# A change to a kernel

A Trainium2 kernel in raw Bass. Each change is traced through the code before it is run; then its result is given, and at the end why.

## The inputs

From the reference program:

~~~python
kernel_name = 'mk_flamingo_gated_d2_seqx_r8_74ca0c'
~~~

The reference program's inputs, by name, type and shape:

~~~text
x: float32 [128, 64, 128]
ctx_1024: float32 [128, 64, 128]
g_xattn: float32 [2]
g_ffn: float32 [2]
L0_xattn_Wq: float32 [128, 128]
L0_xattn_bq: float32 [128]
L0_xattn_Wk: float32 [128, 128]
L0_xattn_bk: float32 [128]
L0_xattn_Wv: float32 [128, 128]
L0_xattn_bv: float32 [128]
L0_xattn_Wo: float32 [128, 128]
L0_xattn_bo: float32 [128]
L0_ffn_W1: float32 [8, 128, 512]
L0_ffn_b1: float32 [8, 512]
L0_ffn_W2: float32 [8, 512, 128]
L0_ffn_b2: float32 [8, 128]
L1_xattn_W_vk: float32 [128, 128]
L1_xattn_b_vk: float32 [128]
L1_xattn_W_lk: float32 [128, 128]
L1_xattn_b_lk: float32 [128]
L1_xattn_W_vv: float32 [128, 128]
L1_xattn_b_vv: float32 [128]
L1_xattn_W_lv: float32 [128, 128]
L1_xattn_b_lv: float32 [128]
L1_ffn_gate_w: float32 [8, 128]
L1_ffn_gate_bias: float32 [8]
L1_ffn_w1: float32 [8, 128, 128]
L1_ffn_w3: float32 [8, 128, 128]
L1_ffn_w2: float32 [8, 128, 128]
L1_ffn_sw1: float32 [256, 128]
L1_ffn_sw3: float32 [256, 128]
L1_ffn_sw2: float32 [128, 256]
~~~

## The kernel

This version passes the check below. Parts that the changes do not touch are left out, as marked.

~~~python
from contextlib import ExitStack
import concourse.bass as bass
from concourse import mybir
F32 = mybir.dt.float32
F32R = mybir.dt.float32r
I32 = mybir.dt.int32
ALU = mybir.AluOpType
ACT = mybir.ActivationFunctionType
X = mybir.AxisListType.X
P = 128
D = 128
TILES = 4
CH = TILES * P
SEQ = 64
HEADS, HD = 16, 8
HH = HEADS * HEADS
# ... lines 17 to 28 left out
BLOCKS = (4, 4, 4, 4)
NC = sum(BLOCKS)
RT = P
SUB = 2
KMAX = CH // RT * max(BLOCKS)
GT = KMAX + 1
NT = [-(-(CH // RT * s + 7) // SUB) * SUB for s in BLOCKS]
SPARE = 8
ROWS = (8 * GT + SPARE) * RT
W2C = FJ * D + FJ
FIRST = [sum(BLOCKS[:b]) for b in range(len(BLOCKS))]
LAST = [sum(BLOCKS[:b + 1]) - 1 for b in range(len(BLOCKS))]
PAIRS = [n // SUB for n in NT]
PAIR0 = [sum(PAIRS[:b]) for b in range(len(BLOCKS))]
# ... lines 43 to 51 stand in the diff
    _first = max(START[_b], _end + 1)
    _room = START[_b + 1] - _first if _b + 1 < len(BLOCKS) else _n
    for _i in range(_n):
        PLACE[_first + (_i * _room // _n if _room > _n else _i)] = _b, _i - LEAD
    _end = max(PLACE)
    if _b + 1 < len(BLOCKS):
        START[_b + 1] = max(START[_b + 1], _end + 1)
C0 = []
for _c in range(NC):
# ... lines 61 to 68 stand in the diff
C_LATER = {0: "xt2", 1: "sc", 4: "val", 5: "att", 7: "xt3"}
def a_part(half):
    return half // 16 - 1, half % 16
def c_parts(tick):
    return [(c, tick - C0[c]) for c in range(NC) if -4 <= tick - C0[c] < 8]
def d_parts(tick):
    return [(c, tick - C0[c] - 8) for c in range(NC) if 0 <= tick - C0[c] - 8 <= 8]
def has(c):
    return 0 <= c < NC
class Signal:
    def __init__(self, sem, per):
        self.sem, self.per = sem, per
    def at(self, c, k=None):
        return c * self.per + (self.per if k is None else k)
def tail_uses(half):
    s, k = a_part(half)
    p, r = s + 1, s - 1
    stages = {3: [(0, "ot", r), (1, "kv0", p)], 5: [(0, "wo", r), (1, "kv1", p)], 7: [(0, "xt0", p)], 10: [(0, "q", p)],
              13: [(0, "rank", r)], 14: [(0, "totals", r)] if r in LAST else []}
    return [(i, name, c) for i, name, c in stages.get(k, []) if has(c)]
def place(half, back=0):
    if half not in PLACE:
        return None
    b, i = PLACE[half]
    i -= back
    return (PAIR0[b] + i // 4, i % 4) if 0 <= i < 4 * PAIRS[b] else None
def at_place(half, back, wanted):
    found = place(half, back)
    return found[0] if found is not None and found[1] == wanted else None
# ... lines 98 to 103 stand in the diff
        tick, later = half // 2, half % 2
        order = [(None, "bt", t) for t in sorted_next(half) if tick >= CROSS] + tail_uses(half)
        if not later:
            order += [(None, "lg", d) for d, k in d_parts(tick) if k == 0]
        stages = C_LATER if later else C_FIRST
        order += [(None, stages[k], c) for c, k in c_parts(tick) if k in stages]
        for i, name, c in order:
            if i is None:
                i, turn = turn, 1 - turn
# ... lines 113 to 115 left out
USE = bank_uses()
def unit_banks():
    pairs, sums, last_pair, last_sum = {}, {}, {}, {}
    for d in range(NC):
        for pos, u in sorted(UNIT_IN.items()):
            i = (d * UNITS + u) % 2 if 2 * C0[d] + 16 + pos > EXPERTS_END + 1 else 0
            pairs[d, u] = i, last_pair.get(i)
            last_pair[i] = d * UNITS + u
        for pos, u in sorted(UNIT_OUT.items()):
            if u > 0:
                i = (d * (1 + E1) + u) % 2 if 2 * C0[d] + 16 + pos > EXPERTS_END + 1 else 0
# ... lines 127 to 129 left out
PAIR, SUM = unit_banks()
YOF, YOLD, _old = [], [], {}
for _t in range(NPAIRS):
    _late = max(h for h in PLACE if at_place(h, LEAD, 3) == _t) >= 2 * C0[0] + 14
# ... lines 134 to 139 left out
for _name, _n in (("kv", 2 * D), ("mv", 2 * 8), ("mx", 32), ("rec", 32), ("hsum", 4), ("hle", 68), ("htr", 4),
                  ("slot", 4 * max(BLOCKS)), ("nt", 8), ("end", 8), ("gap", 8), ("skipped", 8), ("h", max(NT)), ("u", max(NT))):
    SM[_name] = slice(_at, _at + _n)
    _at += _n
assert _at <= CH
def build(nc, x, ctx_in, g_x, g_f, w_small, w1, w2, w13, w2u, bias_rows, bias_cols, bias2, out):
    x_v = x.rearrange("(c j p) d -> c p j d", j=TILES, p=P)
    out_v = out.rearrange("(c j p) d -> c p j d", j=TILES, p=P)
    xs = [nc.dram_tensor(f"xs{b}", (ROWS, 2 * D), F32, kind="Internal").ap() for b in range(len(BLOCKS))]
    x2d = [nc.dram_tensor(f"x2d{b}", (NT[b] * RT, D), F32, kind="Internal").ap() for b in range(len(BLOCKS))]
    with ExitStack() as stack:
        def sb(name, shape, dt=F32):
            return stack.enter_context(nc.sbuf_tensor(name, shape, dt))
        def bank(name):
            return stack.enter_context(nc.psum_tensor(name, [P, CH], F32))
        def sem(name):
            return stack.enter_context(nc.semaphore(name))
        def signal(name, per=1):
            return Signal(sem(name), per)
# ... lines 159 to 164 left out
        ident, upper, ones = sb("ident", [P, P]), sb("upper", [P, P]), sb("ones", [P, P])
# ... lines 166 to 171 left out
        before = sb("before", [P, E1, E1])
# ... lines 173 to 177 left out
        ctx_t, xt0, ot = (sb(n, [P, CH]) for n in ("ctx_t", "xt0", "ot"))
# ... lines 179 to 181 left out
        prod, own_prod = sb("prod", [P, 2, HH * HD]), sb("own_prod", [P, HH * HD])
# ... lines 183 to 188 left out
        oh = [oh_all[:, c, :, :] for c in range(NC)]
        run_end = sb("run_end", [P, E0])
        spick = sb("spick", [P, TILES, E0])
        slots, homes = sb("slots", [P, NC, TILES], I32), sb("homes", [P, NC, TILES], I32)
        t_cmp = sb("t_cmp", [P, E0, KMAX])
        t_cum = sb("t_cum", [1, E0, E0])
        t_skip = sb("t_skip", [P, E0, E0])
        t_over, t_home = sb("t_over", [P, max(BLOCKS), TILES, E0]), sb("t_home", [P, max(BLOCKS), TILES])
        t_ge, t_gg = sb("t_ge", [1, max(NT), E0]), sb("t_gg", [1, max(NT), E0])
# ... lines 198 to 204 stand in the diff
        bt = [sb(f"bt{i}", [P, SUB * RT]) for i in range(2)]
        hid = [sb(f"hid{i}", [P, FJ, SUB * RT]) for i in range(2)]
        x2s = [sb(f"x2s{i}", [P, SUB, D]) for i in range(2)]
        x2 = [sb(f"x2_{i}", [P, TILES, D]) for i in range(2)]
        xn2 = sb("xn2", [P, TILES, D])
        xt2, ctx2_t, vk_t, lk_t = (sb(n, [P, CH]) for n in ("xt2", "ctx2_t", "vk_t", "lk_t"))
        vv_sb = sb("vv_sb", [P, TILES, D])
        u_sb = vv_sb
        sc_sb = sb("sc_sb", [P, TILES, SEQ])
# ... lines 214 to 220 stand in the diff
        lg_sum, lg, sc1, scg, bs1, gate = (sb(n, [P, TILES, E1]) for n in ("lg_sum", "lg", "sc1", "scg", "bs1", "gate"))
        lmx, lsum, lrec = (sb(n, [P, TILES]) for n in ("lmx", "lsum", "lrec"))
        cmp_gt, cmp_eq = sb("cmp_gt", [P, TILES, E1, E1]), sb("cmp_eq", [P, TILES, E1, E1])
        rank = sb("rank", [P, TILES, E1])
        stats, mv23 = sb("stats", [P, 4, TILES, 6]), sb("mv23", [P, 2, TILES, 2])
        ve, nmean, rstd, nmr = (sb(n, [P, 4, TILES]) for n in ("ve", "nmean", "rstd", "nmr"))
        raw = [hu[:, i, :] for i in range(2)]
        M = [bank("MA"), bank("MC")]
        ZB, YB = [bank("ZB0"), bank("ZB1")], bank("YB")
# ... lines 230 to 232 left out
        def sm(name, i=0, n=None):
            at = SM[name].start + i
            return small[:, at:at + (SM[name].stop - SM[name].start if n is None else n)]
# ... lines 236 to 244 left out
        PIECES = UNITS * 2 * P // CH
        ld_raw = [signal(f"ld_raw{i}", 16) for i in range(2)]
        raw_hi, raw_lo = signal("raw_hi", 2), signal("raw_lo")
        m_full, m_free = [sem("ma_full"), sem("mc_full")], [sem("ma_free"), sem("mc_free")]
        ln_stats = [signal(f"ln_stats{k}", 3) for k in range(4)]
        ln_rstd = [signal(f"ln_rstd{k}", 2) for k in range(4)]
        ln_done = [signal(f"ln_done{k}") for k in range(4)]
        ld_x, ld_ca = signal("ld_x", 16), signal("ld_ctx_a", 16)
        ld_xr = [signal(f"ld_xrow{i}", 16) for i in range(2)]
        pool_qk, pool_av = signal("pool_qk", PT), signal("pool_av", PT)
        own_qk, own_av, kv_part = signal("own_qk"), signal("own_av"), signal("kv_part")
        score0, sub0, exp0, rec0_s = signal("score0", TILES), signal("sub0", 4), signal("exp0", 2), signal("rec0_s", 4)
        av_sum, o_ready = signal("av_sum", TILES), signal("o_ready", 2)
        pick = signal("expert_pick", 8)
        run_s = signal("run_start")
        slot_s = signal("slots_ready", 2)
# ... lines 261 to 267 stand in the diff
        pe_z, relu_s = signal("pe_z", FJ), signal("relu_ready", FJ * SUB)
        pe_y, x2_s = signal("pe_y"), signal("x2_ready")
        st_x2 = [signal(f"st_x2_{i}", 16) for i in range(2)]
        ld_x2 = [signal(f"ld_x2_{j}", 16) for j in range(TILES)]
        ld_cc = signal("ld_ctx_c", 16)
        sub1, exp1, bd_s = signal("sub1"), signal("exp1"), signal("blockdiag_ready", 4)
        ut_hi_s = signal("ut_hi_ready")
        lsub, lexp, route = signal("lsub", 3), signal("lexp"), signal("route", 11)
        pe_up, pe_gate = signal("pe_up", UNITS), signal("pe_gate", UNITS)
        silu_s, hu_s = signal("silu_ready", UNITS), signal("hu_ready", UNITS)
        pe_f, xd_s = signal("pe_ffn1", 1 + E1), signal("xd_step", 1 + E1)
        st_out = signal("st_out", 16)
        block = stack.enter_context(nc.Block())
        def filled(eng, name, c):
            i, n = USE[name, c]
            eng.wait_ge(m_full[i], n)
            return M[i]
        def emptied(eng, name, c):
            i, n = USE[name, c]
            eng.wait_ge(m_free[i], n)
        def free_of(name, c):
            return m_free[USE[name, c][0]]
        CONV0 = 9
        def conv_piece(i):
            ns = slice(i * CH, (i + 1) * CH)
            return w13[:, ns], w13_hi[:, ns], w13_lo[:, ns]
        POOL_CONSTS, DVE_CONSTS = 21, 8
        @block.sync
        def _(sp):
            def load_pair(t):
                b, i = PBLOCK[t], SUB * (t - PAIR0[PBLOCK[t]])
                if i == 0:
                    for r in (LAST[b] - 1, LAST[b]):
                        for st in st_xs[r % 2]:
# ... lines 302 to 312 stand in the diff
                    sp.wait_ge(pe_z.sem, pe_z.at(2 * (t - 2) + 1))
                for k in range(SUB):
                    h = sp.value_load(tab_h[b][0:1, i + k:i + k + 1], min_val=0, max_val=E0 - 1)
                    sp.dma_start(w1b[t % 2][:, k, :, :], w1[bass.ds(h, 2)].rearrange("e p n -> p e n")).then_inc(ld_w1[t % 2].sem, 16)
            def load_w2(t):
                b, i = PBLOCK[t], SUB * (t - PAIR0[PBLOCK[t]])
                if t >= 3:
                    sp.wait_ge(pe_y.sem, pe_y.at(2 * (t - 3) + 1))
                for k in range(SUB):
                    h = sp.value_load(tab_h[b][0:1, i + k:i + k + 1], min_val=0, max_val=E0 - 1)
                    sp.dma_start(w2b[t % 3][:, k, :, :], w2[bass.ds(h, 2)].rearrange("e p n -> p e n")).then_inc(ld_w2[t % 3].sem, 16)
                    sp.dma_start(b2b[t % 3][:, k, :], bias2[bass.ds(h, 2)]).then_inc(ld_w2[t % 3].sem, 16)
            def store_x2(t):
                b, i = PBLOCK[t], SUB * (t - PAIR0[PBLOCK[t]])
                sp.wait_ge(x2_s.sem, x2_s.at(t))
                sp.dma_start(x2d[b][i * RT:(i + SUB) * RT].rearrange("(k p) d -> p k d", p=P), x2s[t % 2][:, :, :]).then_inc(st_x2[t % 2].sem, 16)
            def pads(b):
                sp.wait_ge(tab_s.sem, tab_s.at(b))
                for g in range(E0):
                    v = sp.value_load(tab_pad[b][0:1, g:g + 1], min_val=0, max_val=ROWS - RT)
                    sp.dma_start(xs[b][bass.ds(v, RT)], zrow[:]).then_inc(st_pad.sem, 16)
# ... lines 334 to 336 left out
            sp.dma_start(ctx_t[:], ctx_in[:, 0:CH]).then_inc(ld_ca.sem, 16)
# ... lines 338 to 342 left out
            for b in range(len(BLOCKS)):
                sp.dma_start(xs[b][8 * GT * RT:ROWS].rearrange("(k p) d -> p k d", p=P),
                             zrow[:].unsqueeze(1).broadcast_to([P, SPARE, 2 * D])).then_inc(st_zero.sem, 16)
            for half in range(2 * TICKS):
# ... lines 347 to 349 left out
                if k == 7 and has(p + 1):
                    filled(sp, "kv1", p)
                    sp.dma_start(ctx_t[:], ctx_in[:, (p + 1) * CH:(p + 2) * CH]).then_inc(ld_ca.sem, 16)
# ... lines 353 to 355 left out
                if k == 11 and has(a):
                    if has(a - 2):
                        for st in st_xs[a % 2]:
                            sp.wait_ge(st.sem, st.at(a // 2 - 1))
                    sp.dma_start(xrow[a % 2][:, :, 0:D], x_v[a]).then_inc(ld_xr[a % 2].sem, 16)
                i = tick - CONV0
                if not later and 0 <= i < PIECES:
                    if i >= 2:
                        sp.wait_ge(raw_lo.sem, raw_lo.at(i - 2))
# ... lines 365 to 372 stand in the diff
                    load_pair(t + 1)
                    load_w1(t + 1)
# ... lines 375 to 380 stand in the diff
                t = at_place(half, 4, 3)
                if t is not None and t + 3 < NPAIRS and PBLOCK[t + 3] == PBLOCK[t]:
                    load_w2(t + 3)
# ... lines 384 to 391 stand in the diff
                            if has(c - 1):
                                filled(sp, "val", c - 1)
                            sp.dma_start(ctx2_t[:], ctx_in[:, c * CH:(c + 1) * CH]).then_inc(ld_cc.sem, 16)
                    for d in range(NC):
                        if tick == C0[d] + 17:
                            sp.wait_ge(xd_s.sem, xd_s.at(d))
                            sp.dma_start(out_v[d], xd[:]).then_inc(st_out.sem, 16)
            sp.wait_ge(st_out.sem, st_out.at(NC - 1))
        @block.gpsimd
        def _(pool):
            def consts():
                pool.memset(ident[:], 0.0).then_inc(s_pool, 1)
# ... lines 404 to 407 left out
                pool.memset(below[:], float(RT)).then_inc(s_pool, 1)
# ... lines 409 to 413 left out
                pool.affine_select(out=ident[:], in_=ident[:], compare_op=ALU.not_equal, fill=1.0, base=0,
# ... lines 415 to 425 left out
                pool.iota(base_i[:], pattern=[[GT * RT // P, E0]], base=0, channel_multiplier=0).then_inc(s_pool, 1)
                pool.iota(full_i[:], pattern=[[GT * RT, E0], [RT, KMAX]], base=0, channel_multiplier=0).then_inc(s_pool, 1)
# ... lines 428 to 430 left out
            def norm(k, c):
# ... lines 432 to 436 left out
                pool.tensor_tensor(out=nmr[:, k, :], in0=nmean[:, k, :], in1=rstd[:, k, :], op=ALU.mult).then_inc(ln_rstd[k].sem, 1)
            def times_k(a, t):
# ... lines 439 to 441 left out
                elif has(a - 1):
                    pool.wait_ge(av_sum.sem, av_sum.at(a - 1, 2 + t))
                q = q_sb[a % 2][:, t, :].rearrange("p (h d) -> p h d", h=HEADS)
                kk = kv_sb[a % 2][:, t, 0:D].rearrange("p (e d) -> p e d", e=HEADS)
                pool.tensor_tensor(out=prod[:, t % 2, :].rearrange("p (h e d) -> p h e d", h=HEADS, e=HEADS),
                                   in0=q.unsqueeze(2).broadcast_to([P, HEADS, HEADS, HD]),
                                   in1=kk.unsqueeze(1).broadcast_to([P, HEADS, HEADS, HD]),
                                   op=ALU.mult).then_inc(pool_qk.sem, 1)
            def times_v(a, t):
# ... lines 451 to 456 left out
                pool.tensor_tensor(out=prod[:, (t + 1) % 2, :].rearrange("p (h d e) -> p h d e", h=HEADS, e=HEADS),
                                   in0=s0[:, t, :, :].unsqueeze(2).broadcast_to([P, HEADS, HD, HEADS]),
                                   in1=v.unsqueeze(1).broadcast_to([P, HEADS, HD, HEADS]),
                                   op=ALU.mult).then_inc(pool_av.sem, 1)
            def scatter(r):
# ... lines 462 to 464 left out
                for j in range(TILES):
                    pool.indirect_dma_start(xs[b], bass.IndirectOffsetOnAxis(ap=slots[:, r, j:j + 1], axis=0),
                                            xrow[r % 2][:, j, :], None).then_inc(st_xs[r % 2][j].sem, 16)
            def gather(c, js):
                b = BLOCK_OF[c]
                last = PAIR0[b] + PAIRS[b] - 1
                for t in (last - 1, last):
# ... lines 472 to 475 left out
                for j in js:
                    pool.indirect_dma_start(x2[c % 2][:, j, :], None, x2d[b],
                                            bass.IndirectOffsetOnAxis(ap=homes[:, c, j:j + 1], axis=0)).then_inc(ld_x2[j].sem, 16)
# ... lines 479 to 506 left out
        def _(act):
# ... lines 508 to 516 left out
            def normed(k, dst, src, c, js=range(TILES)):
                act.wait_ge(ln_rstd[k].sem, ln_rstd[k].at(c))
                for j in js:
                    last = act.activation(dst(j), src(j), ACT.Identity, bias=nmr[:, k, j:j + 1], scale=rstd[:, k, j:j + 1])
                if js[-1] == TILES - 1:
                    last.then_inc(ln_done[k].sem, 1)
# ... lines 523 to 533 left out
            def relus(n, js):
# ... lines 535 to 538 left out
                for j in js:
                    act.wait_ge(pe_z.sem, pe_z.at(n, (j | 1) + 1))
                    for k in range(SUB):
                        at = (j % 2) * SUB * RT + k * RT
                        act.activation(hid[n % 2][:, j, k * RT:(k + 1) * RT], ZB[j // 2][:, at:at + RT], ACT.Relu,
                                       bias=w2b[t % 3][:, k, e, FJ * D + j:FJ * D + j + 1]).then_inc(relu_s.sem, 1)
            def sorted_out(t):
                if ("bt", t) in USE:
                    b, free = filled(act, "bt", t), free_of("bt", t)
                else:
                    act.wait_ge(pe_bt.sem, pe_bt.at(t))
                    b, free = ZD[0], bt_s.sem
                if t >= 2:
                    act.wait_ge(pe_z.sem, pe_z.at(2 * (t - 2) + 1))
                act.activation(bt[t % 2][:], b[:, 0:SUB * RT], ACT.Copy).then_inc(free, 1)
            def exp_heads(a, pair):
                act.wait_ge(sub0.sem, sub0.at(a, 2 * pair + 2))
                sv = s0[:, 2 * pair:2 * pair + 2, :, :].rearrange("p t h e -> p (t h e)")
# ... lines 557 to 561 left out
                act.activation(su[:, u % 2, :], unit_pair[PAIR[d, u][0]][0][:], ACT.Silu).then_inc(silu_s.sem, 1)
            act.wait_ge(s_g, 32)
            act.activation(tg[:], gates_raw[:], ACT.Tanh).then_inc(s_act0, 1)
            weights()
            act.wait_ge(s_cols, 16)
            for half in range(2 * TICKS):
                tick, later = half // 2, half % 2
                s, k = a_part(half)
                p, a, r = s + 1, s, s - 1
                made = place(half, 1)
# ... lines 572 to 579 stand in the diff
                    plain(ot[:], "ot", r)
                if k == 5 and has(p):
                    keys_values(p, 0)
                if k in (5, 6) and has(p):
                    normed(0, lambda j: xn0[:, j, :], lambda j: x0[:, j, :], p, (0, 1) if k == 5 else (2, 3))
                if k == 6 and has(a):
                    exp_heads(a, 0)
                if k == 7 and has(p):
                    keys_values(p, 1)
                if k == 8 and has(p):
# ... lines 590 to 623 left out
                if later:
                    for c, kc in c_parts(tick):
# ... lines 626 to 631 left out
                        if kc == 7:
                            if has(c - 1):
                                filled(act, "xt3", c - 1)
                            normed(3, lambda j: xn3[:, j, :], lambda j: x3[:, j, :], c)
# ... lines 636 to 643 left out
        def _(dve):
            def consts():
# ... lines 646 to 654 left out
                step(dve.tensor_scalar(tgh[:], tg[:, 2:3], 0.5, None, ALU.mult))
# ... lines 656 to 661 left out
            def norm_stats(k, src, c):
                mv = sm("mv", 8 * k, 8).rearrange("p (j n) -> p j n", j=TILES) if k < 2 else mv23[:, k - 2]
                for j in range(TILES):
                    last = dve.bn_stats(stats[:, k, j, :], src(j))
                last.then_inc(ln_stats[k].sem, 1)
                dve.wait_ge(ln_stats[k].sem, ln_stats[k].at(c, 1))
                for j in range(TILES):
                    last = dve.bn_aggr(mv[:, j, :], stats[:, k, j, :])
                last.then_inc(ln_stats[k].sem, 1)
# ... lines 671 to 673 left out
                dve.tensor_scalar(nmean[:, k, :], mv[:, :, 0], -1.0, None, ALU.mult)
                dve.tensor_scalar(ve[:, k, :], mv[:, :, 1], EPS, None, ALU.add).then_inc(ln_stats[k].sem, 1)
            def queries(p):
                b = filled(dve, "q", p)
                dve.tensor_tensor(out=q_sb[p % 2][:], in0=tiles(b), in1=brow[:, BQ:BQ + D].unsqueeze(1).broadcast_to([P, TILES, D]),
                                  op=ALU.add).then_inc(free_of("q", p), 1)
            def keys_values(p, half):
                b = filled(dve, f"kv{half}", p)
                dve.tensor_tensor(out=kv_sb[p % 2][:, 2 * half:2 * half + 2, :],
                                  in0=b[:, :].rearrange("p (j d) -> p j d", j=2),
                                  in1=brow[:, BKV:BKV + 2 * D].unsqueeze(1).broadcast_to([P, 2, 2 * D]),
                                  op=ALU.add).then_inc(free_of(f"kv{half}", p), 1)
# ... lines 686 to 691 left out
            def own_times_k(a):
# ... lines 693 to 695 left out
                kk = kv_own[:, 0:D].rearrange("p (e d) -> p e d", e=HEADS)
                dve.tensor_tensor(out=own_prod[:].rearrange("p (h e d) -> p h e d", h=HEADS, e=HEADS),
                                  in0=q.unsqueeze(2).broadcast_to([P, HEADS, HEADS, HD]),
                                  in1=kk.unsqueeze(1).broadcast_to([P, HEADS, HEADS, HD]),
                                  op=ALU.mult).then_inc(own_qk.sem, 1)
            def own_times_v(a):
                dve.wait_ge(exp0.sem, exp0.at(a, 2))
                v = kv_own[:, D:2 * D].rearrange("p (d e) -> p d e", e=HEADS)
                dve.tensor_tensor(out=own_prod[:].rearrange("p (h d e) -> p h d e", h=HEADS, e=HEADS),
                                  in0=s0[:, PT, :, :].unsqueeze(2).broadcast_to([P, HEADS, HD, HEADS]),
                                  in1=v.unsqueeze(1).broadcast_to([P, HEADS, HD, HEADS]),
                                  op=ALU.mult).then_inc(own_av.sem, 1)
            def head_scores(a, t):
# ... lines 709 to 712 left out
                src = prod[:, t % 2, :] if t < PT else own_prod[:]
                dve.tensor_reduce(out=s0[:, t, :, :].rearrange("p h e -> p (h e)"),
                                  in_=src.rearrange("p (g d) -> p g d", d=HD), axis=X, op=ALU.add).then_inc(score0.sem, 1)
            def head_max(a, pair):
                ts = slice(2 * pair, 2 * pair + 2)
                dve.wait_ge(score0.sem, score0.at(a, 2 * pair + 2))
                dve.tensor_reduce(out=mx0, in_=s0[:, ts, :, :].rearrange("p t h e -> p (t h) e"), axis=X, op=ALU.max).then_inc(sub0.sem, 1)
                dve.wait_ge(sub0.sem, sub0.at(a, 2 * pair + 1))
# ... lines 721 to 723 left out
            def head_sum(a, pair):
                ts = slice(2 * pair, 2 * pair + 2)
                dve.wait_ge(exp0.sem, exp0.at(a, pair + 1))
                dve.tensor_reduce(out=sum0[:, ts, :], in_=s0[:, ts, :, :], axis=X, op=ALU.add).then_inc(rec0_s.sem, 1)
                dve.wait_ge(rec0_s.sem, rec0_s.at(a, 2 * pair + 1))
                dve.reciprocal(rec0, sum0[:, ts, :].rearrange("p t h -> p (t h)")).then_inc(rec0_s.sem, 1)
            def head_out(a, t):
# ... lines 731 to 734 left out
                src = prod[:, (t + 1) % 2, :] if t < PT else own_prod[:]
                dve.tensor_reduce(out=o_sb[a % 2][:, t, :], in_=src.rearrange("p (g e) -> p g e", e=HEADS),
                                  axis=X, op=ALU.add).then_inc(av_sum.sem, 1)
            def head_scale(a, pair):
                ts = slice(2 * pair, 2 * pair + 2)
                dve.wait_ge(av_sum.sem, av_sum.at(a, 2 * pair + 2))
                dve.wait_ge(rec0_s.sem, rec0_s.at(a, 2 * pair + 2))
                o = o_sb[a % 2][:, ts, :].rearrange("p t (h d) -> p (t h) d", h=HEADS)
                dve.tensor_tensor(out=o, in0=o, in1=rec0.unsqueeze(2).broadcast_to([P, 2 * HEADS, HD]),
                                  op=ALU.mult).then_inc(o_ready.sem, 1)
            def attended(r):
# ... lines 746 to 748 left out
                dve.scalar_tensor_tensor(out=xv, in0=tiles(b), scalar=tg[:, 0:1], in1=xv, op0=ALU.mult, op1=ALU.add).then_inc(free_of("wo", r), 1)
            def pick_group(r):
# ... lines 751 to 757 left out
                dve.tensor_reduce(out=sm("hsum"), in_=row[:, :, D:D + 2], axis=X, op=ALU.add).then_inc(s, 1)
# ... lines 759 to 762 left out
                dve.scalar_tensor_tensor(out=hle, in0=hs, scalar=-1.0, in1=th_, op0=ALU.mult, op1=ALU.is_ge).then_inc(s, 1)
# ... lines 764 to 766 left out
                dve.tensor_reduce(out=sm("htr"), in_=hge[:], axis=X, op=ALU.add).then_inc(s, 1)
# ... lines 768 to 771 left out
                dve.tensor_reduce(out=o[:, 0:TILES, :], in_=heq[:], axis=X, op=ALU.add).then_inc(s, 1)
                dve.wait_ge(pick.sem, pick.at(r, 7))
                total = o.rearrange("p j g -> p g j")
                if r in LAST:
                    if BLOCK_OF[r] > 0:
                        filled(dve, "totals", LAST[BLOCK_OF[r] - 1])
                    dve.tensor_reduce(out=run_end[:], in_=total, axis=X, op=ALU.add).then_inc(s, 1)
                else:
                    dve.tensor_reduce(out=oh[r + 1][:, TILES, :], in_=total, axis=X, op=ALU.add).then_inc(s, 1)
            def pick_slots(r):
                b = filled(dve, "rank", r)
                dve.tensor_tensor(out=spick[:], in0=b[:, 0:TILES * E0].rearrange("p (j g) -> p j g", j=TILES), in1=oh[r][:, 0:TILES, :],
                                  op=ALU.mult).then_inc(free_of("rank", r), 1)
                emptied(dve, "rank", r)
                dve.tensor_reduce(out=slot_f[:, r - FIRST[BLOCK_OF[r]], :], in_=spick[:], axis=X, op=ALU.add).then_inc(slot_s.sem, 1)
                dve.wait_ge(slot_s.sem, slot_s.at(r, 1))
                dve.tensor_copy(slots[:, r, :], slot_f[:, r - FIRST[BLOCK_OF[r]], :]).then_inc(slot_s.sem, 1)
            def table(r):
# ... lines 790 to 799 left out
                dve.tensor_reduce(out=t_nt, in_=t_cmp[:], axis=X, op=ALU.add).then_inc(s, 1)
                dve.wait_ge(tab_s.sem, tab_s.at(b, 2))
                dve.tensor_tensor(out=t_cum[:], in0=t_nt[0:1, :].unsqueeze(1).broadcast_to([1, E0, E0]), in1=upto[:], op=ALU.mult).then_inc(s, 1)
                dve.tensor_scalar(t_gap, t_nt, -1.0, float(GT), ALU.mult, ALU.add).then_inc(s, 1)
                dve.wait_ge(tab_s.sem, tab_s.at(b, 4))
                dve.tensor_reduce(out=t_end[0:1, :], in_=t_cum[:], axis=X, op=ALU.add).then_inc(s, 1)
# ... lines 806 to 809 left out
                dve.tensor_reduce(out=t_h[0:1, 0:n], in_=t_ge[:, 0:n, :], axis=X, op=ALU.add).then_inc(s, 1)
                dve.tensor_tensor(out=t_gg[:, 0:n, :], in0=t_ge[:, 0:n, :], in1=t_gap[0:1, :].unsqueeze(1).broadcast_to([1, n, E0]),
                                  op=ALU.mult).then_inc(s, 1)
                dve.wait_ge(tab_s.sem, tab_s.at(b, 8))
                dve.tensor_reduce(out=t_u[0:1, 0:n], in_=t_gg[:, 0:n, :], axis=X, op=ALU.add).then_inc(s, 1)
                dve.tensor_scalar(t_h[0:1, 0:n], t_h[0:1, 0:n], float(E0 - 1), None, ALU.min).then_inc(s, 1)
                dve.wait_ge(tab_s.sem, tab_s.at(b, 10))
                dve.tensor_tensor(out=t_u[0:1, 0:n], in0=t_u[0:1, 0:n], in1=tile_f[:, 0:n], op=ALU.add).then_inc(s, 1)
# ... lines 818 to 821 left out
            def find_homes(r):
                b = BLOCK_OF[r]
                c0, n, h = FIRST[b], BLOCKS[b], home_s.sem
                t_gap, t_skipped = sm("gap"), sm("skipped")
                dve.tensor_tensor(out=t_skip[:], in0=t_gap.unsqueeze(1).broadcast_to([P, E0, E0]), in1=below[:], op=ALU.mult).then_inc(h, 1)
                dve.wait_ge(home_s.sem, home_s.at(b, 1))
                dve.tensor_reduce(out=t_skipped, in_=t_skip[:], axis=X, op=ALU.add).then_inc(h, 1)
                dve.wait_ge(home_s.sem, home_s.at(b, 2))
                for i in range(n):
                    dve.tensor_tensor(out=t_over[:, i, :, :], in0=oh_all[:, c0 + i, 0:TILES, :],
                                      in1=t_skipped.unsqueeze(1).broadcast_to([P, TILES, E0]), op=ALU.mult).then_inc(h, max(BLOCKS) + 1 - n if i == 0 else 1)
                dve.wait_ge(home_s.sem, home_s.at(b, 2 + max(BLOCKS)))
                dve.tensor_reduce(out=t_home[:, 0:n, :], in_=t_over[:, 0:n, :, :], axis=X, op=ALU.add).then_inc(h, 1)
                dve.wait_ge(home_s.sem, home_s.at(b, 3 + max(BLOCKS)))
                dve.tensor_tensor(out=homes[:, c0:c0 + n, :], in0=slot_f[:, 0:n, :], in1=t_home[:, 0:n, :], op=ALU.subtract).then_inc(h, 1)
                dve.wait_ge(home_s.sem, home_s.at(b))
            def expert_sum(t):
                dve.wait_ge(pe_y.sem, pe_y.at(2 * t + 1))
# ... lines 840 to 846 stand in the diff
                                  op=ALU.add).then_inc(free_of(*use), 1)
            def score_max(c):
                b = filled(dve, "sc", c)
                sv = b[:, 0:TILES * SEQ].rearrange("p (j n) -> p j n", n=SEQ)
                dve.tensor_reduce(out=mx1[:], in_=sv, axis=X, op=ALU.max).then_inc(sub1.sem, 1)
                dve.wait_ge(sub1.sem, sub1.at(c))
                dve.tensor_tensor(out=sc_sb[:], in0=sv, in1=mx1[:].unsqueeze(2).broadcast_to([P, TILES, SEQ]),
                                  op=ALU.subtract).then_inc(free_of("sc", c), 1)
            def score_parts(c):
                dve.wait_ge(exp1.sem, exp1.at(c))
                dve.tensor_reduce(out=sum1[:], in_=sc_sb[:], axis=X, op=ALU.add).then_inc(bd_s.sem, 1)
# ... lines 858 to 860 left out
                for h in range(2):
                    ps = slice(h * SEQ, (h + 1) * SEQ)
                    dve.tensor_tensor(out=blockdiag[ps, :, h * SEQ:(h + 1) * SEQ], in0=sc_sb[ps, :, :],
                                      in1=rec1[ps, :].unsqueeze(2).broadcast_to([SEQ, TILES, SEQ]),
                                      op=ALU.mult).then_inc(bd_s.sem, 1)
            def residual3(c):
# ... lines 867 to 870 left out
                dve.scalar_tensor_tensor(out=x3[:], in0=tiles(b), scalar=tg[:, 1:2], in1=x2[c % 2][:], op0=ALU.mult, op1=ALU.add).then_inc(free_of("att", c), 1)
                emptied(dve, "att", c)
                norm_stats(3, lambda j: x3[:, j, :], c)
            def logits_max(d):
                b = filled(dve, "lg", d)
                l = b[:, 0:2 * TILES * E1].rearrange("p (j h e) -> p j h e", h=2, e=E1)
                dve.tensor_reduce(out=lg_sum[:], in_=l.rearrange("p j h e -> p j e h"), axis=X, op=ALU.add).then_inc(free_of("lg", d), 1)
# ... lines 878 to 882 left out
            def route_tokens(d):
                r = route.sem
                dve.wait_ge(lexp.sem, lexp.at(d))
                dve.tensor_reduce(out=lsum[:], in_=lg[:], axis=X, op=ALU.add).then_inc(r, 1)
# ... lines 887 to 889 left out
                dve.tensor_tensor(out=sc1[:], in0=lg[:], in1=lrec[:].unsqueeze(2).broadcast_to([P, TILES, E1]), op=ALU.mult).then_inc(r, 1)
                dve.wait_ge(route.sem, route.at(d, 3))
                dve.tensor_tensor(out=bs1[:], in0=sc1[:], in1=brow[:, BG:BG + E1].unsqueeze(1).broadcast_to([P, TILES, E1]),
                                  op=ALU.add).then_inc(r, 1)
                dve.tensor_scalar(scg[:], sc1[:], tg[:, 3:4], None, ALU.mult).then_inc(r, 1)
# ... lines 895 to 900 left out
                dve.tensor_tensor(out=cmp_eq[:], in0=cmp_eq[:], in1=before[:].unsqueeze(1).broadcast_to([P, TILES, E1, E1]),
                                  op=ALU.mult).then_inc(r, 1)
                dve.wait_ge(route.sem, route.at(d, 8))
                dve.tensor_tensor(out=cmp_gt[:], in0=cmp_gt[:], in1=cmp_eq[:], op=ALU.add).then_inc(r, 1)
                dve.wait_ge(route.sem, route.at(d, 9))
                dve.tensor_reduce(out=rank[:], in_=cmp_gt[:], axis=X, op=ALU.add).then_inc(r, 1)
                dve.wait_ge(route.sem, route.at(d, 10))
                dve.scalar_tensor_tensor(out=gate[:], in0=rank[:], scalar=2.0, in1=scg[:], op0=ALU.is_lt, op1=ALU.mult).then_inc(r, 1)
                dve.wait_ge(route.sem, route.at(d, 11))
            def unit_gated(d, u):
# ... lines 911 to 914 left out
                elif has(d - 1):
                    dve.wait_ge(pe_f.sem, pe_f.at(d - 1, E1 + u))
                dve.tensor_tensor(out=hu[:, u % 2, :], in0=su[:, u % 2, :], in1=unit_pair[PAIR[d, u][0]][1][:], op=ALU.mult).then_inc(hu_s.sem, 1)
            def unit_sum(d, u):
                if u == 0:
                    return
                if u == 1:
# ... lines 922 to 924 left out
                    dve.scalar_tensor_tensor(out=xd[:], in0=tiles(unit_sums[SUM[d, u][0]]), scalar=tg[:, 3:4], in1=x3[:], op0=ALU.mult, op1=ALU.add).then_inc(xd_s.sem, 1)
# ... lines 926 to 929 left out
                for j in range(TILES):
                    last = dve.scalar_tensor_tensor(out=xd[:, j, :], in0=b[:, j * P:(j + 1) * P], scalar=gate[:, j, u - SHARED:u - SHARED + 1],
                                                    in1=xd[:, j, :], op0=ALU.mult, op1=ALU.add)
                last.then_inc(xd_s.sem, 1)
# ... lines 934 to 939 left out
            for half in range(2 * TICKS):
# ... lines 941 to 980 left out
                    own_times_v(a)
                if k == 15:
                    if has(a):
                        head_scale(a, 0)
                        head_sum(a, 1)
                    if has(p):
                        own_keys_values(p)
                    if has(r):
                        pick_slots(r)
# ... lines 990 to 996 stand in the diff
                    i = tick - CONV0 - 1
                    if 0 <= i < PIECES:
                        lo = conv_piece(i)[2]
                        dve.wait_ge(raw_hi.sem, raw_hi.at(i))
                        dve.tensor_tensor(out=lo, in0=raw[i % 2], in1=ZB[i % 2][:], op=ALU.subtract).then_inc(raw_lo.sem, 1)
                    for d, kd in d_parts(tick):
                        if kd == 0:
                            logits_max(d)
                    for c, kc in c_parts(tick):
# ... lines 1006 to 1032 left out
        def _(pe):
            made = [0, 0]
            def fill(name, c):
                i, n = USE[name, c]
# ... lines 1037 to 1041 left out
            def full(name, c):
                return m_full[USE[name, c][0]]
            def transposes(bank_, src):
                for j in range(TILES):
                    last = pe.transpose(bank_[:, j * P:(j + 1) * P], src[:, j, :], ident[:])
                return last
            def by_token(bank_, t, w, width, which=range(TILES), start=True):
                for n, j in enumerate(which):
                    last = pe.matmul(bank_[:, n * width:(n + 1) * width], t[:, j * P:(j + 1) * P], ws[:, w:w + width], start=start, stop=start or j == which[-1])
                return last
            def three(dst, l_hi, l_lo, r_hi, r_lo):
                pe.matmul(dst, l_hi, r_hi, start=True, stop=False)
                pe.matmul(dst, l_lo, r_hi, start=False, stop=False)
                return pe.matmul(dst, l_hi, r_lo, start=False, stop=True)
            def sorted_t(t):
                if ("bt", t) in USE:
                    b, done = fill("bt", t), full("bt", t)
                else:
                    b = ZD[0]
                    if t == 0:
                        pe.wait_ge(raw_lo.sem, raw_lo.at(PIECES - 1))
# ... lines 1063 to 1071 stand in the diff
                if ("bt", t) in USE:
                    emptied(pe, "bt", t)
                else:
                    pe.wait_ge(bt_s.sem, bt_s.at(t))
                pe.wait_ge(ld_w1[t % 2].sem, ld_w1[t % 2].at(t // 2))
                if n > 0:
                    pe.wait_ge(relu_s.sem, relu_s.at(n - 1, SUB * (js[-1] + 1)))
                for j in js:
                    for k in range(SUB):
                        at = (j % 2) * SUB * RT + k * RT
                        last = pe.matmul(ZB[j // 2][:, at:at + RT], w1b[t % 2][:, k, e, j * P:(j + 1) * P], bt[t % 2][:, k * RT:(k + 1) * RT],
                                         start=True, stop=True)
                    last.then_inc(pe_z.sem, 1)
            def expert_out(n, k):
                t, e = n // 2, n % 2
                b = sum_bank[YOF[t]]
                if e == 0 and k == 0:
                    if YOLD[t] is not None:
                        pe.wait_ge(x2_s.sem, x2_s.at(YOLD[t]))
                    pe.wait_ge(ld_w2[t % 3].sem, ld_w2[t % 3].at(t // 3))
                    pe.matmul(b[:, 0:SUB * RT], ones[0:2, :], b2b[t % 3][:, :, :].rearrange("e k d -> e (k d)"), start=True, stop=False)
                pe.wait_ge(relu_s.sem, relu_s.at(n))
                for f in range(FJ):
                    last = pe.matmul(b[:, k * D:(k + 1) * D], hid[n % 2][:, f, k * RT:(k + 1) * RT], w2b[t % 3][:, k, e, f * D:(f + 1) * D],
                                     start=False, stop=(e == 1 and k == SUB - 1 and f == FJ - 1))
                if k == SUB - 1:
                    last.then_inc(pe_y.sem, 1)
            def unit_in(d, u):
                pair, earlier = PAIR[d, u]
# ... lines 1101 to 1106 stand in the diff
                        pe.wait_ge(relu_s.sem, relu_s.at(2 * NPAIRS - 1))
                    ns = slice((2 * u + i) * P, (2 * u + i + 1) * P)
                    three(unit_pair[pair][i][:], w13_hi[:, ns], w13_lo[:, ns], ut_hi[:], ut_lo[:]).then_inc(done.sem, 1)
            def unit_out(d, u):
                if u == 0:
                    return
                i, earlier = SUM[d, u]
                b = unit_sums[i]
                if earlier is not None:
                    pe.wait_ge(xd_s.sem, earlier + 1)
                elif i == 0:
                    pe.wait_ge(home_s.sem, home_s.at(len(BLOCKS) - 1))
                else:
                    pe.wait_ge(x2_s.sem, x2_s.at(NPAIRS - 1))
                pe.wait_ge(hu_s.sem, hu_s.at(d, u + 1))
                for j in range(TILES):
                    js = slice(j * P, (j + 1) * P)
                    if u == 1:
                        for v in range(SHARED):
                            last = pe.matmul(b[:, js], hu[:, v, js], w2u_sb[:, v, :], start=(v == 0), stop=(v == SHARED - 1))
                    else:
                        last = pe.matmul(b[:, js], hu[:, u % 2, js], w2u_sb[:, u, :], start=True, stop=True)
                last.then_inc(pe_f.sem, 1)
# ... lines 1130 to 1138 left out
            def attention(half):
                for _, name, c in tail_uses(half):
# ... lines 1141 to 1160 left out
                    if name == "rank":
# ... lines 1162 to 1166 left out
                        for j in range(TILES - 1):
                            last = pe.matmul(b[:, (j + 1) * E0:cols], ones[:], o[:, j, :].unsqueeze(1).broadcast_to([P, TILES - 1 - j, E0]),
                                             start=False, stop=(j == TILES - 2))
                        last.then_inc(full(name, c), 1)
                    if name == "totals":
                        pe.matmul(b[:, 0:E0], ones[:], run_end[:], start=True, stop=True).then_inc(full(name, c), 1)
            def cross(name, c):
                b = fill(name, c)
                done = full(name, c)
                if name == "lg":
                    emptied(pe, "xt3", c)
                    for j in range(TILES):
# ... lines 1179 to 1181 left out
                        last = pe.matmul(b[:, cols], ut_lo[:, js], wg_high[:], start=False, stop=True)
                    last.then_inc(done, 1)
# ... lines 1184 to 1192 left out
                if name == "sc":
                    emptied(pe, "vk", c)
                    emptied(pe, "lk", c)
                    for j in range(TILES):
                        for h in range(2):
                            ts = slice(j * P + h * SEQ, j * P + (h + 1) * SEQ)
                            last = pe.matmul(b[h * SEQ:(h + 1) * SEQ, j * SEQ:(j + 1) * SEQ], vk_t[:, ts], lk_t[:, ts], start=True, stop=True)
                    last.then_inc(done, 1)
# ... lines 1201 to 1205 left out
                if name == "val":
                    emptied(pe, "vv", c)
                    for j in range(TILES):
                        js = slice(j * P, (j + 1) * P)
                        pe.matmul(b[:, js], ctx2_t[:, js], ws[:, WLV:WLV + D], start=True, stop=False)
                        last = pe.matmul(b[:, js], blockdiag[:, j, :], vv_sb[:, j, :], start=False, stop=True)
                    last.then_inc(done, 1)
                if name == "att":
                    emptied(pe, "bdt", c)
                    emptied(pe, "val", c)
                    for j in range(TILES):
                        last = pe.matmul(b[:, j * P:(j + 1) * P], blockdiag_t[:, j, :], u_sb[:, j, :], start=True, stop=True)
                    last.then_inc(done, 1)
                if name == "xt3":
                    pe.wait_ge(ln_done[3].sem, ln_done[3].at(c))
                    transposes(b, xn3).then_inc(done, 1)
# ... lines 1222 to 1226 left out
            for half in range(2 * TICKS):
                tick, later = half // 2, half % 2
                now = place(half)
                if now is not None:
                    t, i = now
                    expert_in(2 * t + i // 2, (0, 1) if i % 2 == 0 else (2, 3))
                for t in sorted_next(half):
# ... lines 1234 to 1245 left out
                behind = place(half, LEAD)
                if behind is not None:
# ... lines 1248 to 1287 left out
~~~

## The check

Each version is built for the chip and then run in the instruction-level simulator with its race detector on. The run must end, and the outputs must be finite and agree with the reference within bounds. A version can fail by a data race, a semaphore race, a deadlock, NaN or inf, wrong values, a read of memory that it has not written, or a refusal by the build. The simulator fills memory that was never written with NaN and refuses most reads of bytes that still belong to an earlier tile.

## Change 1, to the kernel above

~~~diff
--- before.py
+++ after.py
@@ -43,9 +43,9 @@
 BLOCK_OF = [b for b, s in enumerate(BLOCKS) for _ in range(s)]
 PBLOCK = [b for b, n in enumerate(PAIRS) for _ in range(n)]
 NPAIRS = sum(PAIRS)
-LEAD, TRAIL = 3, 5
+LEAD, TRAIL = 3, 6
 SPAN = [4 * n + LEAD + TRAIL for n in PAIRS]
-START = [16 * (last + 3) + 10 for last in LAST]
+START = [16 * (last + 3) + 12 for last in LAST]
 PLACE = {}
 _end = -1
 for _b, _n in enumerate(SPAN):
@@ -61,8 +61,10 @@
     _ready = max(h for h, (b, _) in PLACE.items() if b == BLOCK_OF[_c]) // 2 + 5
     C0.append(max(_ready, C0[-1] + 8 if C0 else 8 * (NC + 1)))
 TICKS = C0[-1] + 18
-CROSS = C0[0] - 4
+CROSS = C0[0] + 6
 EXPERTS_END = max(PLACE)
+BEGIN = {min(h for h in PLACE if PLACE[h][0] == b) - 3: b for b in range(len(BLOCKS))}
+XB = 4
 UNIT_IN = {1: 0, 2: 1, 4: 2, 5: 3, 7: 4, 8: 5, 10: 6, 11: 7, 13: 8, 14: 9}
 UNIT_OUT = {pos + 2: u for pos, u in UNIT_IN.items()}
 C_FIRST = {0: "lk", 1: "vk", 2: "vv", 4: "bdt"}
@@ -98,6 +100,7 @@
 def sorted_next(half):
     t = at_place(half, -LEAD, 0)
     return [] if t is None else [t]
+UNSHARED = max(t for h in range(2 * CROSS) for t in sorted_next(h))
 def bank_uses():
     uses, count, turn = {}, [0, 0], 0
     for half in range(2 * TICKS):
@@ -198,7 +201,7 @@
         tab_h = [sb(f"tab_h{b}", [1, NT[b]], I32) for b in range(len(BLOCKS))]
         tab_u = [sb(f"tab_u{b}", [1, NT[b]], I32) for b in range(len(BLOCKS))]
         tab_pad = [sb(f"tab_pad{b}", [1, E0], I32) for b in range(len(BLOCKS))]
-        xb = [sb(f"xb{i}", [P, SUB, 2 * D]) for i in range(3)]
+        xb = [sb(f"xb{i}", [P, SUB, 2 * D]) for i in range(XB)]
         w1b = [sb(f"w1b{i}", [P, SUB, 2, FJ * P]) for i in range(2)]
         w2b = [sb(f"w2b{i}", [P, SUB, 2, W2C]) for i in range(3)]
         b2b = [sb(f"b2b{i}", [2, SUB, D]) for i in range(3)]
@@ -214,7 +217,7 @@
         mx1, sum1, rec1 = (sb(n, [P, TILES]) for n in ("mx1", "sum1", "rec1"))
         blockdiag, blockdiag_t = sb("blockdiag", [P, TILES, P]), sb("blockdiag_t", [P, TILES, P])
         x3 = own_prod[:, 0:CH].rearrange("p (j d) -> p j d", j=TILES)
-        xn3 = sb("xn3", [P, TILES, D])
+        xn3 = prod[:, 0, 0:CH].rearrange("p (j d) -> p j d", j=TILES)
         ut_hi, ut_lo = sb("ut_hi", [P, CH], F32R), sb("ut_lo", [P, CH], F32R)
         su, hu = own_prod[:, CH:3 * CH].rearrange("p (i n) -> p i n", i=2), sb("hu", [P, 2, CH])
         xd = own_prod[:, 3 * CH:4 * CH].rearrange("p (j d) -> p j d", j=TILES)
@@ -261,7 +264,7 @@
         st_xs = [[signal(f"st_xs{i}_{j}", 16) for j in range(TILES)] for i in range(2)]
         tab_s, home_s = signal("table_ready", 13), signal("homes_ready", 4 + max(BLOCKS))
         st_zero, st_pad = signal("st_zero", 16 * len(BLOCKS)), signal("st_pad", 16 * E0)
-        ld_xb = [signal(f"ld_xb{i}", SUB * 16) for i in range(3)]
+        ld_xb = [signal(f"ld_xb{i}", SUB * 16) for i in range(XB)]
         ld_w1 = [signal(f"ld_w1_{i}", SUB * 16) for i in range(2)]
         ld_w2 = [signal(f"ld_w2_{i}", SUB * 32) for i in range(3)]
         pe_bt, bt_s = signal("pe_bt"), signal("bt_ready")
@@ -302,11 +305,11 @@
                             sp.wait_ge(st.sem, st.at(r // 2))
                     sp.wait_ge(st_zero.sem, st_zero.at(0))
                     sp.wait_ge(st_pad.sem, st_pad.at(b))
-                if t >= 3:
-                    sp.wait_ge(x2_s.sem, x2_s.at(t - 3))
+                if t >= XB:
+                    sp.wait_ge(x2_s.sem, x2_s.at(t - XB))
                 for k in range(SUB):
                     u = sp.value_load(tab_u[b][0:1, i + k:i + k + 1], min_val=0, max_val=8 * GT + SPARE - 1)
-                    sp.dma_start(xb[t % 3][:, k, :], xs[b][bass.ds(u * RT, RT)]).then_inc(ld_xb[t % 3].sem, 16)
+                    sp.dma_start(xb[t % XB][:, k, :], xs[b][bass.ds(u * RT, RT)]).then_inc(ld_xb[t % XB].sem, 16)
             def load_w1(t):
                 b, i = PBLOCK[t], SUB * (t - PAIR0[PBLOCK[t]])
                 if t >= 2:
@@ -365,8 +368,8 @@
                     sp.dma_start(raw[i % 2], conv_piece(i)[0]).then_inc(ld_raw[i % 2].sem, 16)
                 if k == 1 and r - 1 in LAST:
                     pads(BLOCK_OF[r - 1])
-                if half in PLACE and PLACE[half][1] == -LEAD:
-                    t = PAIR0[PLACE[half][0]]
+                if half in BEGIN:
+                    t = PAIR0[BEGIN[half]]
                     load_pair(t)
                     load_w1(t)
                     load_w2(t)
@@ -375,6 +378,7 @@
                     load_w2(t + 1)
                     load_pair(t + 2)
                     load_w2(t + 2)
+                    load_pair(t + 3)
                 t = at_place(half, 4, 0)
                 if t is not None and t + 2 < NPAIRS and PBLOCK[t + 2] == PBLOCK[t]:
                     load_w1(t + 2)
@@ -384,8 +388,8 @@
                 t = at_place(half, TRAIL, 3)
                 if t is not None:
                     store_x2(t)
-                    if t + 3 < NPAIRS and PBLOCK[t + 3] == PBLOCK[t]:
-                        load_pair(t + 3)
+                    if t + XB < NPAIRS and PBLOCK[t + XB] == PBLOCK[t]:
+                        load_pair(t + XB)
                 if not later:
                     for c, k in c_parts(tick):
                         if k == -2:
@@ -572,8 +576,11 @@
                 if made is not None:
                     t, i = made
                     relus(2 * t + i // 2, (0, 1) if i % 2 == 0 else (2, 3))
+                for t in sorted_next(half):
+                    if ("bt", t) in USE:
+                        sorted_out(t)
                 t = at_place(half, 1 - LEAD, 0)
-                if t is not None:
+                if t is not None and ("bt", t) not in USE:
                     sorted_out(t)
                 row = xrow[r % 2]
                 if k == 4 and has(r):
@@ -840,7 +847,7 @@
                 if t >= 2:
                     dve.wait_ge(st_x2[t % 2].sem, st_x2[t % 2].at(t // 2 - 1))
                 dve.scalar_tensor_tensor(out=x2s[t % 2][:, :, :], in0=sum_bank[YOF[t]][:, 0:SUB * RT].rearrange("p (k d) -> p k d", k=2), scalar=tgh[:, 0:1],
-                                         in1=xb[t % 3][:, :, 0:D], op0=ALU.mult, op1=ALU.add).then_inc(x2_s.sem, 1)
+                                         in1=xb[t % XB][:, :, 0:D], op0=ALU.mult, op1=ALU.add).then_inc(x2_s.sem, 1)
             def biased(row, dst, *use):
                 b = filled(dve, *use)
                 dve.tensor_tensor(out=dst[:], in0=tiles(b), in1=brow[:, row:row + D].unsqueeze(1).broadcast_to([P, TILES, D]),
@@ -990,7 +997,7 @@
                     if r in LAST:
                         table(r)
                         find_homes(r)
-                t = at_place(half, 4, 3)
+                t = at_place(half, TRAIL - 1, 3)
                 if t is not None:
                     expert_sum(t)
                 if not later:
@@ -1063,9 +1070,9 @@
                     else:
                         pe.wait_ge(bt_s.sem, bt_s.at(t - 1))
                     done = pe_bt.sem
-                pe.wait_ge(ld_xb[t % 3].sem, ld_xb[t % 3].at(t // 3))
+                pe.wait_ge(ld_xb[t % XB].sem, ld_xb[t % XB].at(t // XB))
                 for kk in range(SUB):
-                    last = pe.transpose(b[:, kk * P:(kk + 1) * P], xb[t % 3][:, kk, D:2 * D], ident[:])
+                    last = pe.transpose(b[:, kk * P:(kk + 1) * P], xb[t % XB][:, kk, D:2 * D], ident[:])
                 last.then_inc(done, 1)
             def expert_in(n, js):
                 t, e = n // 2, n % 2
@@ -1101,6 +1108,8 @@
                 for i, (old, done) in enumerate(((silu_s, pe_up), (hu_s, pe_gate))):
                     if earlier is not None:
                         pe.wait_ge(old.sem, earlier + 1)
+                    elif pair == 0 and i == 0:
+                        pe.wait_ge(bt_s.sem, bt_s.at(UNSHARED))
                     elif pair == 0 and i == 1:
                         pe.wait_ge(x2_s.sem, x2_s.at(YLAST[1]))
                     elif pair == 1:
~~~

### Trace

1. The diff, hunk by hunk.
 - `TRAIL` 5→6 and `START` +2: reshapes `SPAN` and `PLACE`.
 - `CROSS` moves from `C0[0] - 4` to `C0[0] + 6`; `BEGIN` and `XB = 4` are new.
 - `UNSHARED`: the last pair whose transposed rows stay in `ZD[0]`.
 - `xb` and `ld_xb`: 3→4 slots.
 - `xn3`: becomes a view of `prod[:, 0, 0:CH]`.
 - `load_pair`, `sorted_t`, `expert_sum`: index by `XB`.
 - SP: first loads at `BEGIN`, a fourth early load, refill by `XB`.
 - ACT: `sorted_out` runs in the same half as `sorted_t` for pairs in `USE`.
 - DVE: `expert_sum` at `TRAIL - 1` instead of 4.
 - PE: `unit_in` gains `bt_s.at(UNSHARED)`.

2. Schedule numbers. `NT` = 24, `PAIRS` = 12, `NPAIRS` = 48, `SPAN` = 48+9 = 57, `START` = 108, 172, 236, 300. Room is 64 for blocks 0 to 2, so half = start + 64j//57 for j = 0..56: 108..170, 172..234, 236..298. The last block runs 300..356. `C0[0]` = max(90, 136) = 136, then steps of 8; c=12 needs 183 and has 232. `CROSS` = 142, i.e. half 284. With j as the offset, local pair t is sorted at j=4t, enters the experts at 4t+3..4t+6, leaves through `expert_out` at 4t+6..4t+9, is summed at 4t+11 and stored at 4t+12. For t=11 these last are 55 and 56, inside the span, so no sum or store is lost.

3. Space. A slot of `xb` is 2·256·4 = 2048 bytes per partition. The old `xn3` was 4·128·4 = 2048 bytes. The net growth is 0, so the SBUF total does not move. The extra semaphore is one `ld_xb`; the core has 256 by the Trainium skill's overview, of which some are reserved, and the total in use cannot be formed.

4. Does `xn3` overwrite live `prod`? `times_k` and `times_v` run for a = s ≤ 15. a=15 covers halves 256..271, and r=15 covers 272..287. `xn3` for c=0 is first written at tick 143, half 287. ACT waits `ln_rstd[3].at(0)`, which follows `norm_stats(3)` on DVE, later in DVE order than `head_out(15)`. That reduction is what reads `prod`, and `own_times_v(a)`/`head_scale(a, 0)` stand at k up to 15 of s=a. The Trainium skill's PSUM page calls the VectorE queue strict FIFO, and `head_scale` waits `av_sum`, a completion of those reads. Pool's writes were waited through `pool_av`. The next write of `xn3` passes `filled(act, "xt3", c - 1)`, so PE has read the old data. The operand shape is [P,4,128], contiguous, a multiple of 4 bytes, legal for ACT output and the PE operand. Closed.

5. `xb` rotation. Load t waits `x2_s.at(t - XB)`, so t=4 waits for sum 0; `ld_xb[0].at(0)` = 32 and the load for t=4 reaches 64, matching `at(t // XB)` = `at(1)`. Sum t follows `pe_y`, hence relu, `bt` and the transpose of the same slot, so both readers are done. All four uses carry `XB`. No second load of a slot is in flight before the earlier count was waited on. Closed.

6. Does SP block on itself at a block start? `BEGIN` = 105, 169, 233, 297. At 169 `load_pair(15)` waits `x2_s.at(11)`. Pair 11 is summed at j=55, half 108+61 = 169. That sum waits `st_x2[1].at(4)`, the store of pair 9, at j=48, half 161. Its own store at half 170 is not needed for the sum. `load_w2(14)` waits `pe_y` of pair 11, complete at j=53, half 167. At 233 and 297 the offsets repeat. At 297 the SP stores of `out` start at tick 153, later. No printed dependency of a half ≤ 297 needs a later SP instruction. At 105 the waits are `st_xs`, `st_zero`, `st_pad`; `pads(0)` was issued at half 97. Closed on the printed lines.

7. `UNSHARED`. Block 2 pairs sort at 236+64·4t'//57: t'=10 gives 280, t'=11 gives 285. So `UNSHARED` = 34 and pair 35 is the first in `USE`, at tick 142 ≥ `CROSS`. `bt_s` gets one increment per unshared pair, 0..34, i.e. 35 = `bt_s.at(34)`. The first unit is at half 288+1 = 289; `sorted_out(34)` is at j=41, half 282. The wait can be met, and it orders the first unit after ACT's last read of `ZD[0]` if `unit_pair[0][0]` is that bank (its definition is left out).

8. Does the earlier ACT drain of "bt" close a cycle? At half h, ACT first does `relus` of half h−1, then waits for PE's `sorted_t` of half h. PE before that runs `expert_in` at h, needing the same j pair of expert n−1, whose relus ACT ran at half h−1. `sorted_out(t)` waits `pe_z` of pair t−2, finished by PE at j = 4(t−2)+6 = 4t−2, before 4t. The M bank of "bt" must be freed of the use two turns back, from an earlier half, such as `att` before `xt3`; `att` is drained by `residual3` on DVE. With fixed-bank tail uses, half 285 has "bt" then "rank"; draining "bt" in the same half helps "rank". Some ACT drains are left out, so this closes on the printed ones only.

9. The later `expert_sum`. PE waits `x2_s.at(YOLD[t])` at j=4t+6. If `YOLD` is t−2, that sum is at j=4t+3: free. For late pairs, `_late` begins at half 286: j=4t'+9 ≥ 45, pair 33 on. The pair 0 unit bank waits `YLAST[1]`, which suggests late pairs use one bank, with `YOLD` = t−1. Its sum is at 4(t−1)+11 = 4t+7, one half after PE asks; the old sum was in the same half.

10. Can that deadlock? DVE must finish half 4t+6 without a PE instruction that follows `expert_out` in that half. In block 3 the PE halves are 306+4j, at 2, 6, 10 and 14 modulo 16: early halves at k = 1, 3, 5, 7, where `C_FIRST` has only "vk" at 1. In block 2, pairs 33, 34 and 35 ask at halves 283, 287 and 292; 283 is the "att" half and 287 the "xt3" half. If `cross` came after `expert_out` in the PE loop, `residual3` at 283 could wait on a blocked PE. Between `for t in sorted_next(half):` and `behind = place(half, LEAD)` stand twelve left-out lines, and the bank order is bt, tail, lg, stages, which is where fills would be issued. If the fills stand there, PE has already issued them, DVE reaches half 4t+7 and the wait is met. The placing of `unit_out` and `unit_sum` is left out too. No printed line closes a cycle.

11. PSUM order of the sum bank: PE's next bias matmul for a pair follows `x2_s` of the earlier user, whichever half it falls in, so a moved sum costs time and not data. `x2s[t % 2]` is still guarded by `st_x2`. Gathers for c=0 come near tick 136, after block 0 is stored at half 170.

12. Weighing. Every renamed buffer, count and alias closes; the `xn3` view of `prod` closes through `ln_rstd[3]` behind `head_out`. The riskiest new point is the one-half delay of `expert_sum` against PE's `x2_s.at(YOLD[t])`; a hang there needs an order in left-out PE lines. The forecast is a pass, with a deadlock as the main alternative.

Verdict before the run: it passes the check (chance of passing: 66 in 100).

### Result

The version passed the check.

## Why change 1 passed

A near version deadlocked:

~~~text
DeadlockException: Deadlock detected!
simulate(): machine quiescent with 6 timeline(s) still parked — deadlock:
  Core 0: ACT waits for PE, PE waits for ACT.
  Core 0: ACT is stuck at I-8446 (EventSemaphore, just before kernel.py:556): ma_full (Sem112) is 84 and must be >= 85. PE I-17077 (Matmult, kernel.py:1074) would add 1, but comes 2 instructions after I-17075, where PE is stuck; 88 more instructions would add to it.
  Core 0: PE is stuck at I-17075 (EventSemaphore, just before kernel.py:1074): ma_free (Sem114) is 83 and must be >= 84. ACT I-8447 (Activation, kernel.py:556) would add 1, but comes 1 instruction after I-8446, where ACT is stuck; 89 more instructions would add to it.
[cut]
~~~

From that version to this one:

~~~diff
--- before.py
+++ after.py
@@ -62,5 +62,5 @@
     C0.append(max(_ready, C0[-1] + 8 if C0 else 8 * (NC + 1)))
 TICKS = C0[-1] + 18
-CROSS = C0[0] - 4
+CROSS = C0[0] + 6
 EXPERTS_END = max(PLACE)
 BEGIN = {min(h for h in PLACE if PLACE[h][0] == b) - 3: b for b in range(len(BLOCKS))}
@@ -101,4 +101,5 @@
     t = at_place(half, -LEAD, 0)
     return [] if t is None else [t]
+UNSHARED = max(t for h in range(2 * CROSS) for t in sorted_next(h))
 def bank_uses():
     uses, count, turn = {}, [0, 0], 0
@@ -1108,4 +1109,6 @@
                     if earlier is not None:
                         pe.wait_ge(old.sem, earlier + 1)
+                    elif pair == 0 and i == 0:
+                        pe.wait_ge(bt_s.sem, bt_s.at(UNSHARED))
                     elif pair == 0 and i == 1:
                         pe.wait_ge(x2_s.sem, x2_s.at(YLAST[1]))
~~~

It could most easily have broken where ACT now drains a shared "bt" bank in the half in which PE fills it. In ACT's order, `sorted_out(t)` stands before `plain(ot[:], "ot", r)`.

With `CROSS = C0[0] - 4` = 132, pair 33 shares a bank. It sorts at half 236 + 64·36//57 = 276, where k = 4 and r = 15. The turn count gives it M[0]. `ot` for chunk 15 filled that bank at half 275. PE's fill of "bt" waits until `ot` is drained. ACT drains `ot` only after `sorted_out(33)`, which waits for that fill.

The message fits exactly: by half 275, bank MA has 16 `ot`, 15 `wo`, 16 `xt0`, 16 `q`, 15 `rank`, 3 `totals`, one "bt", one `lk` and one `vk`, which is 84. PE needs `ma_free` 84 and sees 83; ACT needs `ma_full` 85 and sees 84.

`CROSS = C0[0] + 6` = 142 leaves pairs 33 and 34 in `ZD[0]`. The first shared pair is 35, at half 285, after the last `ot` drain. The kernel before the change had another schedule (`TRAIL` 5, `START` two less): there pair 33 takes M[1] at half 275, while `ot` takes M[0], and it is drained at 276, one half after its fill, so its fill did not wait for the `ot` drain. The rule comes from the code's issue order and the message. The `UNSHARED` wait names the last pair of the longer use of `ZD[0]`; PE's `expert_in` for pair 34 has already waited for that count, at half 284, before the first unit at 289.

On a chip. No chip run of this version is shown, and a pass in the simulator leaves that open.

The trace in hindsight. The forecast was right. Step 8 came nearest to the deciding place, but it tested only `CROSS` = 142. It never asked why `CROSS` moved, nor named ACT's `ot` drain behind `sorted_out`. One false part there: "the use two turns back, from an earlier half, such as `att` before `xt3`". For pair 35 that use is `val` of chunk 0; `att` is on the other bank. Tail uses keep fixed banks outside the turns, so in the near version the use just before "bt" was `ot`.

The other numbers recount correctly. Steps 6, 8, 9 and 10 rested partly on left-out lines; step 7 on the unseen `unit_pair`. The pass settles for the simulator the doubts about `YOLD`, the order in the PE loop and the ACT drains.

To carry over. When a drain moves into the same half as its fill, find the bank's previous use and check that its drain does not stand later on the draining engine. Count fixed-bank uses together with the alternating ones, at every shared fill from the first half where the sharing starts.
